# A change to a kernel

A Trainium2 kernel in raw Bass. Each change is traced through the code before it is run; then its result is given, and at the end why.

## The inputs

From the reference program:

~~~python
kernel_name = 'mk_gnn_preln_d4_gnn_r8_d1b04e'
~~~

The reference program's inputs, by name, type and shape:

~~~text
x: float32 [6250, 96]
src: int32 [206250]
dst: int32 [206250]
edge_attr_32: float32 [206250, 32]
edge_attr_96: float32 [206250, 96]
L0_gnn_W1: float32 [96, 192]
L0_gnn_b1: float32 [192]
L0_gnn_W2: float32 [192, 96]
L0_gnn_b2: float32 [96]
L0_gnn_eps: float32 [1]
L1_gnn_We: float32 [32, 96]
L1_gnn_be: float32 [96]
L1_gnn_W1: float32 [96, 96]
L1_gnn_b1: float32 [96]
L1_gnn_W2: float32 [96, 96]
L1_gnn_b2: float32 [96]
L1_gnn_gamma: float32 [96]
L1_gnn_beta: float32 [96]
L2_gnn_W_in: float32 [96, 96]
L2_gnn_b_in: float32 [96]
L2_gnn_gcn_W: float32 [3, 96, 96]
L2_gnn_gcn_b: float32 [3, 96]
L2_gnn_W_out: float32 [96, 96]
L2_gnn_b_out: float32 [96]
L3_gnn_W: float32 [3, 96, 96]
L3_gnn_att_src: float32 [3, 4, 24]
L3_gnn_att_dst: float32 [3, 4, 24]
L3_gnn_bias: float32 [3, 96]
~~~

## The kernel

This version passes the check below. Parts that the changes do not touch are left out, as marked.

~~~python
import concourse.bass as bass
from concourse import mybir
from contextlib import ExitStack
def gnn_kernel(nc, x, src, dst, edge_attr_32, edge_attr_96, L0_W1, L0_b1, L0_W2, L0_b2, L0_eps,
               L1_We, L1_be, L1_W1, L1_b1, L1_W2, L1_b2, L1_gamma, L1_beta,
               L2_W_in, L2_b_in, L2_gcn_W, L2_gcn_b, L2_W_out, L2_b_out,
               L3_W, L3_att_src, L3_att_dst, L3_bias, out):
    f32, i32, bf16, f16 = mybir.dt.float32, mybir.dt.int32, mybir.dt.bfloat16, mybir.dt.float16
    ALU, ACT, AX = mybir.AluOpType, mybir.ActivationFunctionType, mybir.AxisListType
    DVE, PE, SP, ACTE = (mybir.EngineType.DVE, mybir.EngineType.PE, mybir.EngineType.SP,
                         mybir.EngineType.Activation)
    ds = bass.ds
    P = 128
    N, D = x.shape
    E = src.shape[0]
    DE = edge_attr_32.shape[1]
    LAYERS, HEADS, C = L3_att_src.shape
    WT = D + HEADS
    NB = -(-N // P)
    Q = 4
    NG = -(-NB // Q)
    NBP = NG * Q
    FULL = N // P
    REST = N - FULL * P
    U = 8
    BT = P // HEADS
    TILES = -(-(-(-E // P) + NB) // BT) * BT
    STEPS = -(-TILES // P) * P
    GROUPS = TILES // U
    ITERS = GROUPS // 2
    UN = 4
    ROUNDS = GROUPS // UN
    BATCHES = TILES // BT
    BG = BT // U
# ... lines 35 to 38 left out
    EP = max(d for d in range(1, P + 1) if E % d == 0)
    EF = E // EP
# ... lines 41 to 46 stand in the diff
    PADS = NG
    RING = 10
    ROWS_OF_STRIP = 2
    STRIPS = -(-NB // ROWS_OF_STRIP)
    SORTED = -(-EF // P) * P
    CHUNKS = SORTED // P
    ROWS_TOGETHER = 5
    LANDINGS = EP // ROWS_TOGETHER
    EARLY = 2
    CHASE_RING = 5
    LO_BITS, TALLY_BITS = 13, 11
    PAIR_STEPS = 2 * STRIPS
# ... lines 59 to 64 stand in the diff
        def sb(name, shape, dt=f32):
            return ctx.enter_context(nc.sbuf_tensor("sb_" + name, shape, dt))
        def sem(name):
            return ctx.enter_context(nc.semaphore(name))
        def dram(name, shape, dt):
            return nc.dram_tensor(name, shape, dt, kind="Internal").ap()
        table = dram("feature_table", [NBP * P, D], f32)
        gat_table = dram("attention_table", [NBP * P, WT], f32)
        counts = dram("edge_counts", [PADS + 1, P, SRCS, WIDE], f16)
# ... lines 74 to 79 stand in the diff
        CUT = sb("CUT", [P, BATCHES, P + 1], bf16)
# ... lines 81 to 83 left out
        IDX = sb("IDX", [P, STEPS], i32)
# ... lines 85 to 94 stand in the diff
        cut_now = sb("cut_now", [P, P + 1], bf16)
# ... lines 96 to 98 left out
        ident = sb("ident", [P, P])
# ... lines 100 to 113 left out
        tiles_i = sb("tiles_i", [P, 3], i32)
        row_i = sb("row_i", [P, KC], i32)
# ... lines 116 to 123 stand in the diff
        zb, zT, hid = (a.rearrange("p (q a) -> p q a", q=2) for a in (
            HOT_flat[:, 7 * U * P:8 * U * P], EA_flat[:, 0:1024], G_flat[:, 8 * U * WT - 1024:8 * U * WT]))
        assert 4 * STEPS + P // BT * P <= 8 * U * P
        ring = G_flat[:, 0:RING * ROWS_OF_STRIP * WIDE // 2].bitcast(f16)\
# ... lines 128 to 139 left out
        src_k, place, alone, low = (a[:, 0:SORTED] for a in (H_flat, H_flat[:, 2 * STEPS:], ACC_flat, ACC_flat[:, STEPS:]))
# ... lines 141 to 144 left out
        win_i = [H_flat[:, n * STEPS:(n + 1) * STEPS].bitcast(i32) for n in range(2)]
        win_f = [H_flat[:, 2 * STEPS:3 * STEPS], G_flat[:, 0:STEPS]]
        ind = dabs = ACC_flat[:, 0:STEPS]
# ... lines 148 to 157 stand in the diff
        rel_row = HOT_flat[:, 3 * STEPS:3 * STEPS + STEPS // 2].bitcast(bf16).rearrange("p (c e) -> p c e", e=P)
        by_tile = HOT_flat[:, STEPS:STEPS + TILES].rearrange("p (b t) -> p b t", t=BT)
        by_tile16 = HOT_flat[:, 2 * STEPS:3 * STEPS].bitcast(bf16)[:, 0:TILES].rearrange("p (b t) -> p b t", t=BT)
# ... lines 161 to 174 left out
        sums = [ctx.enter_context(nc.psum_tensor(f"sums{j}", [P, 2, 512], f32)) for j in range(2)]
        lane_tiles = sb("lane_tiles", [P, 3, KC])
        psA, psB, psC, psD = (ctx.enter_context(nc.psum_tensor(f"ps{c}", [P, 512], f32)) for c in "ABCD")
        def row(n):
# ... lines 179 to 184 left out
        x_in, dst_in, const_in, weights_in = sem("x_in"), sem("dst_in"), sem("const_in"), sem("weights_in")
        src_in, places_in, zeros_ready, zeroed = sem("src_in"), sem("places_in"), sem("zeros_ready"), sem("zeroed")
# ... lines 187 to 192 stand in the diff
        rows_in, windows_in = sem("rows_in"), sem("windows_in")
        chain = sem("chain")
        var_ready, root_ready = sem("var_ready"), sem("root_ready")
        table_ready, table_stored = sem("table_ready"), sem("table_stored")
        feature_sums, feature_totals = sem("feature_sums"), sem("feature_totals")
        heads_in = sem("heads_in")
        idx_seen = sem("idx_seen")
        rel_ready = sem("rel_ready")
        cuts_product, cuts_copied = sem("cuts_product"), sem("cuts_copied")
        CUTS = [(q, c) for q in range(P // BT) for c in range(0, KC, 4)]
        rel_rows_made, rel_rows_stored = sem("rel_rows_made"), sem("rel_rows_stored")
        result_ready, out_done = sem("result_ready"), sem("out_done")
        NAMES = ["idx_ready", "attr_in0", "attr_in1", "hot_built", "rows_ready",
                 "seg_done", "acc_step", "ea_flipped", "ea_lifted", "ea_product", "summed",
                 "apart_made", "st_ready", "d_product", "row_in0", "row_in1", "row_in2", "row_in3",
                 "lane_step", "lane_ask", "lane_reply", "exponent", "exp_made",
# ... lines 209 to 215 stand in the diff
            "lifted", "taken", "hid_ready", "ea_lifted", "summed", "hot_built")} | {
# ... lines 217 to 226 stand in the diff
        spread |= {f"strip_in{s}": 16 * (FIRST_STRIPS[s] + NG // 2 * PAIR_STEPS // RING) for s in range(RING)}
# ... lines 228 to 239 stand in the diff
                                 "lane_ask": LANE_ASKS * BATCHES, "lane_reply": LANE_ASKS * BATCHES,
                                 "exponent": 2 * BATCHES, "exp_made": 2 * BATCHES}
                      | {n: GROUPS for n in ("st_ready", "d_product")} | {f"row_in{n}": 16 * GROUPS // 4 for n in range(4)},
# ... lines 243 to 260 left out
        def in_pairs(engine, body):
            with engine.Fori(0, NG // 2) as pair:
# ... lines 263 to 269 stand in the diff
                n = [a for a, _ in PLAN].index(name)
                self.base = {s: START.get(s, 0) + sum(MOVES[k].get(s, 0) for _, k in PLAN[:n]) for s in NAMES}
                self.gathered = GATHERED.get(name)
# ... lines 273 to 282 stand in the diff
                skip_runtime_bounds_check_because="the plan clips them")[1]
        def strip_count(t, pair, q):
            slot = (STRIPS + q) % RING
            nth = FIRST_STRIPS[slot] + q // RING
# ... lines 287 to 289 left out
        def _(sp):
            for to, of in ((src_rows, src), (dst_rows, dst)):
                sp.dma_start(to[0:ET - 1, :], of[0:(ET - 1) * P].rearrange("(r e) -> r e", e=P)).then_inc(rows_in, 16)
# ... lines 293 to 322 left out
            for r in range(P // DE):
                sp.dma_start(WE[r * DE:(r + 1) * DE, r, :], L1_We).then_inc(weights_in, 16)
            tables = [0]
            def store_table(to, of):
                tables[0] += 1
                sp.wait_ge(table_ready, tables[0])
                sp.dma_start(to.rearrange("(b p) d -> p b d", p=P), of).then_inc(table_stored, 16)
            def store_groups(t, to, of):
                by_block = to.rearrange("(b p) d -> p b d", p=P)
# ... lines 332 to 360 stand in the diff
                        n = min(ROWS_OF_STRIP, NB - ROWS_OF_STRIP * k)
                        sp.wait_ge(SEM["strip_read"], STRIPS * b + (t.base["strip_read"] + k + 1 - CHASE_RING))
                        sp.dma_start(chase_ring[:, k % CHASE_RING, 0:n, 0:columns],
                                     counts[ds(b, 1), :, ROWS_OF_STRIP * k:ROWS_OF_STRIP * k + n, 0:columns].squeeze(0))\
                          .then_inc(SEM[f"strip_in{k % CHASE_RING}"], 16)
                sp.wait_ge(due_ready, 1)
                with sp.Fori(0, NG // 2) as pair:
                    for half in range(2):
                        sp.wait_ge(landed, nc.sync.value_load(due[0:1, ds(2 * pair + half, 1)], min_val=1, max_val=LANDINGS))
# ... lines 370 to 372 left out
            def load_strips(t):
# ... lines 374 to 379 left out
                with sp.Fori(0, NG // 2) as pair:
                    for q in range(PAIR_STEPS):
                        slot, k = (STRIPS + q) % RING, q % STRIPS
                        n = min(ROWS_OF_STRIP, NB - ROWS_OF_STRIP * k)
                        sp.wait_ge(SEM["strip_read"], PAIR_STEPS * pair + (t.base["strip_read"] + STRIPS + q + 1 - RING))
                        sp.dma_start(ring[:, slot, 0:n, :], counts[ds(2 * pair + q // STRIPS, 1), :,
                                                                   ROWS_OF_STRIP * k:ROWS_OF_STRIP * k + n, :].squeeze(0))\
                          .then_inc(SEM[f"strip_in{slot}"], 16)
            def load_rows(t, l):
                sp.wait_ge(rel_ready, 3 + l)
                with sp.Fori(0, GROUPS // 4) as it:
                    for j in range(4):
                        sp.wait_ge(SEM["st_ready"], 4 * it + (t.base["st_ready"] + j - 3))
                        sp.dma_start(row_now[:, j, :], rel_rows[ds(4 * U * it + U * j, U), :].rearrange("t e -> (t e)")
# ... lines 394 to 399 stand in the diff
            chase_strips(Stage("L0sum"))
# ... lines 401 to 407 stand in the diff
            for l in range(LAYERS):
                store_groups(Stage(f"gat{l}"), gat_table, ACC)
                load_rows(Stage(f"attend{l}"), l)
            sp.wait_ge(rel_rows_stored, 16)
# ... lines 412 to 416 left out
        def _(pool):
# ... lines 418 to 428 left out
            def load_windows():
                pool.wait_ge(rows_in, 5 * 16)
                pool.wait_ge(plan_ready, 2)
                for n, rows in enumerate((src_rows, dst_rows)):
                    for c in range(KC):
                        pool.indirect_dma_start(win_i[n][:, c * P:(c + 1) * P], None, rows,
                                                bass.IndirectOffsetOnAxis(ap=row_i[:, c:c + 1], axis=0)).then_inc(windows_in, 16)
# ... lines 436 to 448 stand in the diff
                        for q in range(BG):
                            pool.wait_ge(SEM["seg_done"], 8 * it + (freed(t, 8) + BG * half + q + 1))
                            if q == 0:
                                pool.wait_ge(SEM["idx_ready"], 2 * it + (t.base["idx_ready"] + half + 1))
                            pool.sem_inc(idx_seen, 1)
# ... lines 454 to 494 left out
        def _(act):
# ... lines 496 to 520 left out
            for n, (q, c) in enumerate(CUTS):
                act.wait_ge(cuts_product, n + 1)
                to = CUT[:, 4 * c + q:min(4 * (c + 4), BATCHES):4, 0:P]
                nc.scalar.activation(to, (psA, psB, psC, psD)[n % 4][:, 0:to.shape[1] * P].rearrange("p (b e) -> p b e", e=P),
                                     ACT.Copy, scale=-BIG).then_inc(cuts_copied, 1)
            def hot_of(t, to, k, n, slots, place=0):
                act.wait_ge(SEM["seg_done"], n + (freed(t, slots) + 1))
                act.wait_ge(SEM["hot_built"], n + t.base["hot_built"])
                for c in range(U):
                    last = nc.scalar.activation(apart[place][:, c, :], iota_row[:, :], ACT.Abs,
                                                bias=REL_neg[place][:, ds(k + c, 1)])
                last.then_inc(SEM["apart_made"], 1)
                act.wait_ge(SEM["apart_made"], n + (t.base["apart_made"] + 1))
                nc.scalar.activation(HOT[:, to, :, :], apart[place], ACT.Relu, bias=1.0, scale=-1.0)\
                  .then_inc(SEM["hot_built"], 1)
            root(stat[:, 1, :], stat[:, 0, :])
            act.wait_ge(rel_ready, 1)
            with act.Fori(0, ROUNDS) as it:
# ... lines 539 to 544 stand in the diff
            t = Stage("L1")
            def lift_attrs(half, at):
                act.wait_ge(SEM["ea_flipped"], at)
# ... lines 548 to 568 stand in the diff
# ... lines 569 to 572 left out
            for l in range(LAYERS):
# ... lines 574 to 587 left out
                def batch(it, half, more=True):
                    nxt, n = BG * (1 - half), BG * (half + 1)
# ... lines 590 to 602 left out
        def _(pe):
# ... lines 604 to 698 left out
            def segment_group(t, it, unroll, n, hot, slot, width):
                bank = sums[n % 2]
                pe.wait_ge(SEM["acc_step"], unroll * U * it + (t.base["acc_step"] + U * (n - 1)))
                for k in range(U):
# ... lines 703 to 714 stand in the diff
                    pe.wait_ge(SEM["sums_taken"], n + (t.base["sums_taken"] - 1))
                    for k in range(STRIPS):
                        slot = k % CHASE_RING
                        pe.wait_ge(SEM[f"strip_in{slot}"], 16 * STRIPS // CHASE_RING * n
# ... lines 719 to 742 left out
            def spread_stage(t):
# ... lines 744 to 757 left out
                def pair_of_sums(pair, first):
                    for q in range(PAIR_STEPS):
                        half, k, slot = 1 - q // STRIPS, q % STRIPS, (STRIPS + q) % RING
# ... lines 761 to 770 left out
                for k in range(STRIPS):
                    pe.wait_ge(SEM[f"strip_in{k % RING}"], t.base[f"strip_in{k % RING}"] + 16 * (k // RING + 1))
                    strip(0, k, k % RING, banks_of[1][0:2], [True, False])
                pe.wait_ge(SEM["strip_read"], t.base["strip_read"] + STRIPS)
                pe.sem_inc(SEM["virtual_made"], 1)
                pair_of_sums(0, True)
                with pe.Fori(1, NG // 2) as pair:
# ... lines 778 to 784 stand in the diff
            t = Stage("L1")
            def attr_product(half, attr_at, g1, g0):
                half %= 2
                pe.wait_ge(SEM[f"attr_in{half}"], attr_at)
                pe.wait_ge(SEM["ea_lifted"], t.base["ea_lifted"] + g0)
                for q in range(2):
                    last = nc.tensor.transpose(psA[:, q * P:(q + 1) * P], EA[:, half, q * P:(q + 1) * P], ident[:, :])
                last.then_inc(SEM["ea_flipped"], 1)
                pe.wait_ge(SEM["ea_lifted"], t.base["ea_lifted"] + g1)
                pe.wait_ge(SEM["summed"], t.base["summed"] + g0 * 2)
                for q in range(2):
# ... lines 796 to 816 stand in the diff
                nc.tensor.matmul(psB[:, n * D:(n + 1) * D], ones[:, :], HOT[:, 0, n, 0:D],
                                 start=True, stop=True).then_inc(feature_totals, 1)
            dense_stage(Stage("in"), W_IN)
            for l in range(LAYERS):
                dense_stage(Stage(f"gcn{l}"), W_GCN + l)
                pe.wait_ge(SEM["taken"], Stage(f"gcn{l}").end["taken"])
                spread_stage(Stage(f"gcnsum{l}"))
                pe.wait_ge(SEM["sums_taken"], Stage(f"gcnsum{l}").end["sums_taken"])
            dense_stage(Stage("out"), W_OUT)
            for l in range(LAYERS):
                dense_stage(Stage(f"gat{l}"), W_GAT + l)
                t2 = Stage(f"attend{l}")
                def logits(it, n):
# ... lines 830 to 832 left out
                    bank, at = (psA, psB)[n // BG % 2], n % BG * U * part
# ... lines 834 to 889 left out
        def _(dve):
            done = [0]
            v = nc.vector
            def link(ins):
                done[0] += 1
                ins.then_inc(chain, 1)
                dve.wait_ge(chain, done[0])
# ... lines 897 to 1051 left out
            v.tensor_copy(row_i[:, :], late_row).then_inc(plan_ready, 1)
            link(v.tensor_tensor(by_chunk[2], by_chunk[1], ident[:, :].unsqueeze(1).broadcast_to([P, KC, P]), ALU.mult))
            link(v.tensor_reduce(block_row, by_chunk[2], AX.X, ALU.add))
            link(v.tensor_scalar(tile_row, tile_row, float(P), None, ALU.mult))
# ... lines 1056 to 1065 stand in the diff
            link(v.tensor_copy(WTS[:, W_IN:W_OUT + 1, :], psA[0:D, 0:5 * D].rearrange("p (w d) -> p w d", w=5)))
# ... lines 1067 to 1156 left out
            link(v.tensor_scalar(FORE[:, :, P:P + HEADS], prior, -1.0, BIG, ALU.add, ALU.mult))
# ... lines 1158 to 1198 stand in the diff
                    use(g, banks[half][:, 0:Q * D].rearrange("p (b d) -> p b d", b=Q)).then_inc(SEM["taken"], 1)
# ... lines 1200 to 1216 left out
            def whole(bank):
# ... lines 1218 to 1260 left out
            def take_sums(t):
# ... lines 1262 to 1266 left out
                def use(n, half, g, blocks_of=Q):
# ... lines 1268 to 1273 left out
                    to = ACC[:, ds(Q * g, blocks_of), 0:D]
# ... lines 1275 to 1289 left out
                for n in range(NG - 2, NG):
# ... lines 1291 to 1297 stand in the diff
            link(v.scalar_tensor_tensor(X[:, :, :], H[:, :, :], epsp[:, 0:1], X[:, :, :], ALU.mult, ALU.add))
            link(v.tensor_tensor(X[:, :, :], X[:, :, :], over_blocks(row(R_L0B2)), ALU.add))
            dve.wait_ge(rel_rows_stored, 16)
            rows = H[:, 0:NB, :]
            for n in range(PARTS - 1):
# ... lines 1303 to 1327 stand in the diff
            by_feature = H[:, 0:NB, :].rearrange("p b d -> p d b")
# ... lines 1329 to 1348 left out
            def prepare_hop(l, t):
                def prepare(g):
                    part = ds(Q * g, Q)
                    into, agg = H[:, part, :], ACC[:, part, 0:D]
                    if l == 0:
                        return v.tensor_scalar(into, into, 0.0, None, ALU.max)
                    def hop_step(ins, n):
                        ins.then_inc(SEM["hop_step"], 1)
                        dve.wait_ge(SEM["hop_step"], 2 * g + (t.base["hop_step"] + n))
                    hop_step(v.tensor_tensor(agg, agg, dinv[:, part].unsqueeze(2).broadcast_to([P, Q, D]), ALU.mult), 1)
                    hop_step(v.tensor_tensor(agg, agg, row(R_GCNB + l - 1).broadcast_to([P, Q, D]), ALU.add), 2)
                    return v.scalar_tensor_tensor(into, agg, 0.0, into, ALU.max, ALU.add)
# ... lines 1361 to 1380 left out
            take(t, lambda g, p: v.tensor_tensor(X[:, ds(Q * g, Q), :], p, X[:, ds(Q * g, Q), :], ALU.add),
                 prepare=prepare_hop(LAYERS, t))
            normalise()
            for l in range(LAYERS):
# ... lines 1385 to 1401 left out
                        link(v.tensor_tensor(DD[:, :, :], DD[:, :, :], DDP[:, :, s, :], ALU.subtract))
# ... lines 1403 to 1409 stand in the diff
                link(v.memset(ACC[:, :, :], 0.0))
# ... lines 1411 to 1414 left out
                top, worth = LW[:, 1, 0:P], lone[0:1, 4:8]
# ... lines 1416 to 1599 left out
~~~

## The check

Each version is built for the chip and then run in the instruction-level simulator with its race detector on. The run must end, and the outputs must be finite and agree with the reference within bounds. A version can fail by a data race, a semaphore race, a deadlock, NaN or inf, wrong values, a read of memory that it has not written, or a refusal by the build. The simulator fills memory that was never written with NaN and refuses most reads of bytes that still belong to an earlier tile.

## Change 1, to the kernel above

~~~diff
--- before.py
+++ after.py
@@ -41,6 +41,12 @@
     ET = -(-E // P)
     REM = E - (ET - 1) * P
     KC = -(-STEPS // P)
+    LOADS = -(-ET // U)
+    LAST_LOAD = ET - (LOADS - 1) * U
+    LAG = -(-(NB - 1) // U)
+    RING0, RING1, SIX = 10, 12, 6
+    SIXES = -(-LOADS // SIX)
+    ROUNDS1 = (LOADS - 2) // RING1
     WIDE = Q * P
     SRCS = 64
     LOCAL = SRCS * WIDE
@@ -59,6 +65,8 @@
     assert BATCHES % 2 == 0 and GROUPS % UN == 0 and UN == BG == 4 and STEPS <= 4 * 512 and 0 < REM < P
     assert NG % 2 == 1 and NBP - NB == Q - 1 and PAIR_STEPS % RING == 0 and NB < SRCS - SORTED // WIDE and NB * P + EP <= NG * WIDE
     assert STRIPS % CHASE_RING == 0 and EP % ROWS_TOGETHER == 0 and 26 - LO_BITS + TALLY_BITS <= 24 and EF < 1 << TALLY_BITS
+    assert LOADS % 2 == 0 and LOADS <= GROUPS and 1 < LAST_LOAD < U and LAG + 2 <= RING0 and RING1 - LAG <= SIX and SIXES <= 2 * ROUNDS1 + 2
+    assert ET + NB - 1 <= TILES and LOADS - 1 >= RING0 and RING1 == 2 * SIX
     assert SORTED < LOCAL and (PADS + 1) * P * LOCAL < 1 << 26 and SORTED <= 1 << 11
     ctx = ExitStack()
     with ctx:
@@ -74,6 +82,7 @@
         src_rows = dram("src_rows", [ET, P], i32)
         dst_rows = dram("dst_rows", [ET, P], i32)
         rel_rows = dram("rel_rows", [STEPS, P], bf16)
+        src_cols = dram("src_cols", [P, SIXES * SIX * U], i32)
         X = sb("X", [P, NBP, D])
         H = sb("H", [P, NBP, D])
         ACC = sb("ACC", [P, NBP, WT])
@@ -85,10 +94,11 @@
         REL = sb("REL", [P, STEPS], bf16)
         OUT = sb("OUT", [P, STEPS], bf16)
         EB = sb("EB", [65, STEPS], i32)
-        HOT = sb("HOT", [P, 8, U, P])
-        G = sb("G", [P, 8, U, WT])
+        HG = sb("HG", [P, 8 * U * P + 8 * U * WT])
+        HOT = HG[:, 0:8 * U * P].rearrange("p (s k n) -> p s k n", s=8, k=U)
+        G = HG[:, 8 * U * P:8 * U * (P + WT)].rearrange("p (s k d) -> p s k d", s=8, k=U)
         EA = sb("EA", [P, 2, U * D])
-        NOW = sb("NOW", [P, 2, BT], i32)
+        NOW = sb("NOW", [P, 2, max(BT, SIX * U)], i32)
         SB = sb("SB", [P, P])
         LW = sb("LW", [P, 4, P + HEADS])
         scales = sb("scales", [P, HEADS])
@@ -116,8 +126,8 @@
         due = sb("due", [1, NG - 1], i32)
         H_flat = H[:, :, :].rearrange("p b d -> p (b d)")
         ACC_flat = ACC[:, :, :].rearrange("p b d -> p (b d)")
-        G_flat = G[:, :, :, :].rearrange("p s k d -> p (s k d)")
-        HOT_flat = HOT[:, :, :, :].rearrange("p s k n -> p (s k n)")
+        G_flat = HG[:, 8 * U * P:8 * U * (P + WT)]
+        HOT_flat = HG[:, 0:8 * U * P]
         EA_flat = EA[:, :, :].rearrange("p a b -> p (a b)")
         ST = [EA_flat[:, n * U * P // 2:(n + 1) * U * P // 2].bitcast(bf16).rearrange("p (k e) -> p k e", k=U) for n in range(2)]
         spare = 2 * STEPS
@@ -148,10 +158,18 @@
         first = ACC_flat[:, STEPS:2 * STEPS]
         keep = ACC_flat[:, 2 * STEPS:3 * STEPS]
         block_of = G_flat[:, STEPS:2 * STEPS]
-        apart = [HOT[:, 2, :, :], H_flat[:, 0:U * P].rearrange("p (k n) -> p k n", k=U)]
+        apart = [a[:, 0:U * P].rearrange("p (k n) -> p k n", k=U) for a in (EA_flat, H_flat)]
         row_now = H_flat[:, U * P + TILES:U * P + TILES + 4 * U * P // 2].bitcast(bf16).rearrange("p (b a) -> p b a", b=4)
         assert U * P + TILES + 4 * U * P // 2 <= 3 * STEPS
-        REL_neg = [HOT_flat[:, 3 * U * P:3 * U * P + TILES], H_flat[:, U * P:U * P + TILES]]
+        REL_neg = [HOT_flat[:, 2 * U * P:2 * U * P + TILES], H_flat[:, U * P:U * P + TILES]]
+        at0, at1 = 2 * U * P + TILES, 2 * U * P
+        ring0 = HG[:, at0:at0 + RING0 * U * (D + 1)].rearrange("p (t d) -> p t d", d=D + 1)
+        ring1 = HG[:, at1:at1 + RING1 * U * D].rearrange("p (t d) -> p t d", d=D)
+        cols_now = HG[:, at1 + RING1 * U * D:at1 + RING1 * U * D + SIXES * SIX * U].bitcast(i32)
+        assert at0 + RING0 * U * (D + 1) <= 8 * U * P + spare and at1 + RING1 * U * D + SIXES * SIX * U <= 8 * U * (P + WT)
+        src_tiles, src_turning = H_flat[:, 0:KC * P].bitcast(i32), H_flat[:, STEPS:STEPS + KC * P]
+        src_turned = H_flat[:, 2 * STEPS:2 * STEPS + KC * P].bitcast(i32)
+        assert KC * P <= STEPS and SIXES * SIX * U <= KC * P
         begins, ends, chained = (H_flat[:, n * STEPS:(n + 1) * STEPS] for n in range(3))
         starts = HOT_flat[:, 0:STEPS]
         rel_of, kept = (HOT_flat[:, n * STEPS:(n + 1) * STEPS].rearrange("p (c e) -> p c e", e=P) for n in range(1, 3))
@@ -187,6 +205,9 @@
         slots_ready, scattered, landed = sem("slots_ready"), [sem(f"scattered{n}") for n in range(2)], sem("landed")
         keys_sorted, keys_turned, due_ready = sem("keys_sorted"), sem("keys_turned"), sem("due_ready")
         parts_ready = sem("parts_ready")
+        attr_in = [sem(f"attr_in_ring{n}") for n in range(RING0)]
+        tiles_loaded, tiles_cast, tiles_turned = sem("tiles_loaded"), sem("tiles_cast"), sem("tiles_turned")
+        cols_made, cols_stored, cols_in = sem("cols_made"), sem("cols_stored"), sem("cols_in")
         iota_done, consts_done = sem("iota_done"), sem("consts_done")
         setup_operand, setup_product = sem("setup_operand"), sem("setup_product")
         plan_ready = sem("plan_ready")
@@ -209,7 +230,7 @@
                  "strip_read", "sums_made", "sums_added", "sums_taken", "front_built", "front_made", "front_taken", "virtual_ready",
                  "virtual_made",
                  "prepared", "staged", "flipped", "lifted", "hid_product", "hid_ready", "made", "taken", "scored", "hop_step", "part_step"]
-        NAMES += [f"strip_in{n}" for n in range(RING)] + [f"tile_in{n}" for n in range(UN)]
+        NAMES += [f"strip_in{n}" for n in range(RING)]
         SEM = {n: sem(n) for n in NAMES}
         START = {"seg_done": 8, "acc_step": 2 * U, "flipped": 2, "made": 2, "strip_read": RING} | {n: 2 for n in (
             "sums_made", "sums_taken", "front_made", "front_taken")} | {n: 1 for n in (
@@ -217,10 +238,9 @@
             "st_ready": 4, "d_product": 2}
         LANE_STEPS, LANE_ASKS = 22, 5
         HEAD_STEPS, HEAD_ASKS = 11, 4
-        gather = {"idx_ready": GROUPS // 2}
+        gather = {"idx_ready": SIXES}
         segment = {"apart_made": GROUPS, "hot_built": GROUPS, "seg_done": GROUPS, "acc_step": TILES}
         PARTED = PARTS + 1
-        tiles = {f"tile_in{n}": ROUNDS * U * 16 for n in range(UN)}
         FIRST_STRIPS = [len(range(s, STRIPS, RING)) for s in range(RING)]
         spread = {n: NG for n in ("sums_made", "sums_added", "sums_taken", "front_built")}
         spread |= {"virtual_made": 1, "virtual_ready": 1, "strip_read": NG * STRIPS}
@@ -228,12 +248,12 @@
         chase = {n: NG for n in ("sums_made", "sums_added", "sums_taken", "front_built", "front_made", "front_taken")}
         chase |= {"virtual_ready": 1, "strip_read": NG * STRIPS}
         chase |= {f"strip_in{s}": 16 * NG * STRIPS // CHASE_RING for s in range(CHASE_RING)}
-        attrs = {"attr_in0": ITERS * U * 16, "attr_in1": ITERS * U * 16, "rows_ready": GROUPS}
+        attrs = {"attr_in0": LOADS // 2 * 16, "attr_in1": (LOADS // 2 + 1) * 16, "rows_ready": LOADS}
         dense = {n: NG for n in ("prepared", "staged", "flipped", "lifted", "made", "taken")}
         MOVES = {
-            "sum_attr": segment | tiles,
-            "sum_relu": gather | segment | attrs | {"ea_flipped": GROUPS, "ea_lifted": GROUPS,
-                                                    "ea_product": 2 * GROUPS, "summed": 2 * GROUPS},
+            "sum_attr": segment,
+            "sum_relu": gather | segment | attrs | {"ea_flipped": LOADS, "ea_lifted": LOADS,
+                                                    "ea_product": 2 * LOADS, "summed": 2 * LOADS},
             "spread": spread,
             "chase": chase,
             "attend": segment | {"idx_ready": BATCHES, "rows_ready": GROUPS, "lane_step": LANE_STEPS * BATCHES,
@@ -263,7 +283,7 @@
                 body(2 * pair, 0)
                 body(2 * pair + 1, 1)
             body(NG - 1, 0)
-        GATHERED = {name: [sem(f"gathered{slot}_{name}") for slot in range(UN if kind != "attend" else 8)]
+        GATHERED = {name: [sem(f"gathered{slot}_{name}") for slot in range(SIX if kind != "attend" else 8)]
                     for name, kind in PLAN if "idx_ready" in MOVES[kind]}
         class Stage:
             def __init__(self, name):
@@ -273,10 +293,13 @@
                 self.end = {s: self.base[s] + MOVES[PLAN[n][1]].get(s, 0) for s in NAMES}
         def freed(t, slots):
             return t.base["seg_done"] - slots
-        def firsts(k, n, engine):
+        def places(ring, k, n, engine):
+            row, top = (32, RING0 * U - 1) if ring is ring0 else (0, RING1 * U - 1)
             return nc.values_load_multi_w_load_instructions(
-                EB[32:33, ds(k, n)], engines=(engine,), min_val=0, max_val=E - P,
+                EB[row:row + 1, ds(k, n)], engines=(engine,), min_val=0, max_val=top,
                 skip_runtime_bounds_check_because="the plan clips them")[1]
+        def tiles_of(attr, first, n):
+            return attr[ds(P * first, P * n), :].rearrange("(k p) d -> p k d", p=P)
         def blocks(k, n, engine):
             return nc.values_load_multi_w_load_instructions(
                 EB[64:65, ds(k, n)], engines=(engine,), min_val=0, max_val=NB - 1,
@@ -332,29 +355,41 @@
                 with sp.Fori(0, NG) as g:
                     sp.wait_ge(SEM["taken"], g + (t.base["taken"] + 1))
                     sp.dma_start(by_block[:, ds(Q * g, Q), :], of[:, ds(Q * g, Q), :]).then_inc(table_stored, 16)
-            def load_attrs(t, attr, width, freed):
-                at, name = t.base[freed], SEM[freed]
-                for half in range(2):
-                    e = firsts(half * U, U, SP)
-                    for n in range(U):
-                        sp.dma_start(EA[:, half, n * width:(n + 1) * width],
-                                     attr[ds(e[n], P), :]).then_inc(SEM[f"attr_in{half}"], 16)
-                with sp.Fori(1, ITERS) as it:
-                    e = firsts(2 * U * it, 2 * U, SP)
+            def load_ends(to, attr, arrived):
+                full = ET - 1 - U * (LOADS - 1)
+                sp.dma_start(to[:, 0:full, :], tiles_of(attr, U * (LOADS - 1), full)).then_inc(arrived, 16)
+                sp.dma_start(to[:, full, :], attr[E - P:E, :]).then_inc(arrived, 16)
+            def load_attrs(t, attr):
+                to = [EA[:, half, 0:U * DE].rearrange("p (k d) -> p k d", k=U) for half in range(2)]
+                def load(g, half):
+                    sp.dma_start(to[half], tiles_of(attr, U * g, U)).then_inc(SEM[f"attr_in{half}"], 16)
+                def emptied(g):
+                    sp.wait_ge(SEM["ea_flipped"], g + (t.base["ea_flipped"] - 1))
+                load(0, 0)
+                load(1, 1)
+                with sp.Fori(1, LOADS // 2 - 1) as pair:
                     for half in range(2):
-                        sp.wait_ge(name, 2 * it + (at + half - 1))
-                        for n in range(U):
-                            sp.dma_start(EA[:, half, n * width:(n + 1) * width],
-                                         attr[ds(e[half * U + n], P), :]).then_inc(SEM[f"attr_in{half}"], 16)
+                        emptied(2 * pair + half)
+                        load(2 * pair + half, half)
+                emptied(LOADS - 2)
+                load(LOADS - 2, 0)
+                emptied(LOADS - 1)
+                load_ends(to[1], attr, SEM["attr_in1"])
             def load_tiles(t, attr):
-                with sp.Fori(0, ROUNDS) as it:
-                    for half in range(2):
-                        e = firsts(UN * U * it + 2 * U * half, 2 * U, SP)
-                        for j in range(2 * half, 2 * half + 2):
-                            sp.wait_ge(SEM["seg_done"], UN * it + (freed(t, UN) + j + 1))
-                            for n in range(U):
-                                sp.dma_start(G[:, j, n, 0:D], attr[ds(e[j % 2 * U + n], P), :])\
-                                  .then_inc(SEM[f"tile_in{j}"], 16)
+                def emptied(g):
+                    sp.wait_ge(SEM["seg_done"], g + (t.base["seg_done"] + LAG + 1 - RING0))
+                def load(g, slot):
+                    emptied(g)
+                    sp.dma_start(ring0[:, U * slot:U * (slot + 1), 0:D], tiles_of(attr, U * g, U)).then_inc(attr_in[slot], 16)
+                whole = (LOADS - 1) // RING0
+                with sp.Fori(0, whole) as it:
+                    for slot in range(RING0):
+                        load(RING0 * it + slot, slot)
+                for g in range(RING0 * whole, LOADS - 1):
+                    load(g, g % RING0)
+                emptied(LOADS - 1)
+                slot = (LOADS - 1) % RING0
+                load_ends(ring0[:, U * slot:U * (slot + 1), 0:D], attr, attr_in[slot])
             def chase_strips(t):
                 def load(b, columns):
                     for k in range(STRIPS):
@@ -394,6 +429,7 @@
                                      .partition_broadcast(P)).then_inc(SEM[f"row_in{j}"], 16)
             sp.wait_ge(rel_rows_made, 1)
             sp.dma_start(rel_rows.rearrange("(c p) e -> p c e", p=P), rel_row).then_inc(rel_rows_stored, 16)
+            sp.wait_ge(rel_rows_stored, 16)
             sp.wait_ge(table_ready, 1)
             load_tiles(Stage("L0"), edge_attr_96)
             sp.wait_ge(SEM["seg_done"], Stage("L0").end["seg_done"])
@@ -401,7 +437,7 @@
             tables[0] += 1
             store_table(table, ACCF)
             sp.wait_ge(table_stored, STORED[0])
-            load_attrs(Stage("L1"), edge_attr_32, DE, "ea_flipped")
+            load_attrs(Stage("L1"), edge_attr_32)
             for l in range(LAYERS):
                 sp.wait_ge(SEM["taken"], Stage(f"gcn{l}").base["taken"] + 1)
                 load_strips(Stage(f"gcnsum{l}"))
@@ -436,13 +472,19 @@
             def row_of(to, index, rows, landed):
                 pool.indirect_dma_start(to, None, rows, bass.IndirectOffsetOnAxis(ap=index, axis=0)).then_inc(landed, 16)
             def sums_of(t):
-                with pool.Fori(0, ROUNDS) as it:
-                    for pair in range(UN // 2):
-                        pool.wait_ge(SEM["idx_ready"], UN // 2 * it + (t.base["idx_ready"] + pair + 1))
-                        pool.sem_inc(idx_seen, 1)
-                        for n in range(2 * U):
-                            slot = 2 * pair + n // U
-                            row_of(G[:, slot, n % U, 0:D], NOW[:, pair, n:n + 1], table, t.gathered[slot])
+                def rows(g, six, slot, tiles):
+                    pool.wait_ge(SEM["seg_done"], g + (t.base["seg_done"] + LAG + 1 - RING1))
+                    if slot % SIX == 0:
+                        pool.wait_ge(SEM["idx_ready"], six + (t.base["idx_ready"] + 1))
+                    pool.sem_inc(idx_seen, 1)
+                    for n in range(tiles):
+                        at = slot % SIX * U + n
+                        row_of(ring1[:, U * slot + n, :], NOW[:, slot // SIX, at:at + 1], table, t.gathered[slot % SIX])
+                with pool.Fori(0, ROUNDS1) as it:
+                    for slot in range(RING1):
+                        rows(RING1 * it + slot, 2 * it + slot // SIX, slot, U)
+                for g in range(RING1 * ROUNDS1, LOADS):
+                    rows(g, g // SIX, g % RING1, U if g < LOADS - 1 else LAST_LOAD)
             def attention_rows(t):
                 with pool.Fori(0, BATCHES // 2) as it:
                     for half in range(2):
@@ -539,6 +581,17 @@
                 for j in range(UN):
                     hot_of(Stage("L0"), j % 2, UN * U * it + U * j, UN * it + j, 2)
             root(dinv[:, :], dinv[:, :])
+            act.wait_ge(rows_in, 5 * 16)
+            act.wait_ge(parts_ready, 1)
+            full = ET // P * P
+            act.dma_start(src_tiles[:, 0:full].rearrange("p (c e) -> p c e", e=P),
+                          src_rows[0:full, :].rearrange("(c t) e -> t c e", t=P)).then_inc(tiles_loaded, 16)
+            act.dma_start(src_tiles[0:ET - full, full:full + P], src_rows[full:ET, :]).then_inc(tiles_loaded, 16)
+            act.wait_ge(cols_made, 1)
+            act.dma_start(src_cols, src_turned[:, 0:SIXES * SIX * U]).then_inc(cols_stored, 16)
+            act.wait_ge(cols_stored, 16)
+            act.wait_ge(landed, LANDINGS)
+            act.dma_start(cols_now, src_cols).then_inc(cols_in, 16)
             act.wait_ge(const_in, 14 * 16)
             lift_mlp(Stage("L0mlp"), 2, 0)
             root(stat[:, 1, :], stat[:, 0, :])
@@ -548,21 +601,26 @@
                 half %= 2
                 nc.scalar.activation(EA[:, half, U * DE:U * DE + 2 * P], psA[:, 0:2 * P], ACT.Copy)\
                   .then_inc(SEM["ea_lifted"], 1)
-            def relu(half, at):
+            def relu(slot, at):
                 act.wait_ge(SEM["summed"], at)
-                nc.scalar.activation(G[:, half, :, 0:D], G[:, half, :, 0:D], ACT.Relu).then_inc(SEM["rows_ready"], 1)
+                rows = ring1[:, ds(U * slot, U), :]
+                nc.scalar.activation(rows, rows, ACT.Relu).then_inc(SEM["rows_ready"], 1)
+            def turn(g, half, slot, lifts=True, hots=True, relus=True):
+                if lifts:
+                    lift_attrs(half + 1, g + (t.base["ea_flipped"] + 2))
+                if hots:
+                    hot_of(t, 1 - half, U * g + U, g + 1, 2, place=1)
+                if relus:
+                    relu(slot, 2 * g + (t.base["summed"] + 2))
             act.wait_ge(rel_ready, 2)
             lift_attrs(0, t.base["ea_flipped"] + 1)
-            hot_of(t, 0, 0, 0, 2)
-            def attr_round(it, slots):
-                for j in slots:
-                    lift_attrs(j + 1, UN * it + (t.base["ea_flipped"] + j + 2))
-                    hot_of(t, (j + 1) % 2, UN * U * it + U * (j + 1), UN * it + (j + 1), 2)
-                    relu(j, 2 * UN * it + (t.base["summed"] + 2 * j + 2))
-            with act.Fori(0, ROUNDS - 1) as it:
-                attr_round(it, range(UN))
-            attr_round(ROUNDS - 1, range(UN - 1))
-            relu(UN - 1, t.end["summed"])
+            hot_of(t, 0, 0, 0, 2, place=1)
+            with act.Fori(0, ROUNDS1) as it:
+                with act.Fori(0, RING1 // SIX) as part:
+                    for n in range(SIX):
+                        turn(RING1 * it + SIX * part + n, n % 2, SIX * part + n)
+            for g in range(RING1 * ROUNDS1, GROUPS):
+                turn(g, g % 2, g % RING1, g + 1 < LOADS, g + 1 < GROUPS, g < LOADS)
             lift_mlp(Stage("L1mlp"), 1, 2)
             root(HOT[:, 0, 1, 0:D], HOT[:, 0, 1, 0:D])
             for name in ["in"] + [f"gcn{l}" for l in range(LAYERS)] + ["out"]:
@@ -703,12 +761,24 @@
                     last = nc.tensor.matmul(bank[:, k // 4, k % 4 * width:(k % 4 + 1) * width],
                                             HOT[:, hot, k, :], G[:, slot, k, 0:width], start=True, stop=True)
                 last.then_inc(SEM["seg_done"], 1)
+            def sum_steps(t, g, half, ring, width):
+                place = places(ring, U * g, U, PE)
+                pe.wait_ge(SEM["acc_step"], U * g + (t.base["acc_step"] - U))
+                pe.wait_ge(SEM["hot_built"], g + (t.base["hot_built"] + 1))
+                for k in range(U):
+                    last = nc.tensor.matmul(sums[half][:, k // 4, k % 4 * width:(k % 4 + 1) * width], HOT[:, half, k, :],
+                                            ring[:, ds(place[k], 1), 0:width].squeeze(1), start=True, stop=True)
+                last.then_inc(SEM["seg_done"], 1)
             def tile_sums(t, width):
-                with pe.Fori(0, ROUNDS) as it:
-                    for j in range(UN):
-                        pe.wait_ge(SEM["hot_built"], UN * it + (t.base["hot_built"] + j + 1))
-                        pe.wait_ge(SEM[f"tile_in{j}"], 16 * U * it + (t.base[f"tile_in{j}"] + 16 * U))
-                        segment_group(t, it, UN, j, j % 2, j, width)
+                whole = (LOADS - 1) // RING0
+                with pe.Fori(0, whole) as it:
+                    for slot in range(RING0):
+                        pe.wait_ge(attr_in[slot], 16 * it + 16)
+                        sum_steps(t, RING0 * it + slot, slot % 2, ring0, width)
+                for g in range(RING0 * whole, GROUPS):
+                    if g < LOADS:
+                        pe.wait_ge(attr_in[g % RING0], 16 * (g // RING0 + (1 if g < LOADS - 1 else 2)))
+                    sum_steps(t, g, g % 2, ring0, width)
             banks_of = [(sums[0][:, 0], sums[0][:, 1], sums[1][:, 0], sums[1][:, 1]), (psA, psB, psC, psD)]
             def chase_stage(t):
                 def total(n, half, columns):
@@ -778,7 +848,12 @@
                     pair_of_sums(pair, False)
             tile_sums(Stage("L0"), D + 1)
             pe.wait_ge(SEM["acc_step"], Stage("L0").end["acc_step"])
-            pe.wait_ge(parts_ready, 1)
+            pe.wait_ge(tiles_cast, 1)
+            for c in range(KC):
+                last = nc.tensor.transpose(sums[c // 8][:, c // 4 % 2, c % 4 * P:(c % 4 + 1) * P],
+                                           src_turning[:, c * P:(c + 1) * P], ident[:, :])
+            last.then_inc(tiles_turned, 1)
+            pe.wait_ge(cols_made, 1)
             chase_stage(Stage("L0sum"))
             pe.wait_ge(SEM["front_taken"], Stage("L0sum").end["front_taken"])
             mlp_stage(Stage("L0mlp"), 2, W_L0A, W_L0C)
@@ -796,21 +871,19 @@
                     nc.tensor.matmul((psB, psC)[q][:, 0:4 * D], EA[:, half, U * DE + q * P:U * DE + (q + 1) * P],
                                      WE[:, :, :].rearrange("p a b -> p (a b)"), start=True, stop=True)\
                       .then_inc(SEM["ea_product"], 1)
-            def attr_round(it, slots):
-                for j in slots:
-                    nxt = j + 1
-                    attr_product(nxt, 16 * U * UN // 2 * it + (t.base[f"attr_in{nxt % 2}"] + 16 * U * (nxt // 2 + 1)),
-                                 UN * it + nxt + 1, UN * it + nxt)
-                    relu_sum(it, j)
-            def relu_sum(it, j):
-                pe.wait_ge(SEM["hot_built"], UN * it + (t.base["hot_built"] + j + 1))
-                pe.wait_ge(SEM["rows_ready"], UN * it + (t.base["rows_ready"] + j + 1))
-                segment_group(t, it, UN, j, j % 2, j, D)
-            attr_product(0, t.base["attr_in0"] + 16 * U, 1, 0)
-            with pe.Fori(0, ROUNDS - 1) as it:
-                attr_round(it, range(UN))
-            attr_round(ROUNDS - 1, range(UN - 1))
-            relu_sum(ROUNDS - 1, UN - 1)
+            def turn(g, half, nth, products=True, rows=True):
+                if products:
+                    attr_product(half + 1, 16 * nth + t.base[f"attr_in{1 - half}"], g + 2, g + 1)
+                if rows:
+                    pe.wait_ge(SEM["rows_ready"], g + (t.base["rows_ready"] + 1))
+                sum_steps(t, g, half, ring1, D)
+            attr_product(0, t.base["attr_in0"] + 16, 1, 0)
+            whole = (LOADS - 2) // UN
+            with pe.Fori(0, whole) as it:
+                for j in range(UN):
+                    turn(UN * it + j, j % 2, UN // 2 * it + ((j + 1) // 2 + 1))
+            for g in range(UN * whole, GROUPS):
+                turn(g, g % 2, (g + 1) // 2 + (2 if g + 1 == LOADS - 1 else 1), g + 1 < LOADS, g < LOADS)
             mlp_stage(Stage("L1mlp"), 1, W_L11, W_L12)
             for n in range(2):
                 pe.wait_ge(feature_sums, 1 + n)
@@ -1056,10 +1129,19 @@
             link(v.tensor_scalar(late_row, tile_row, float(E - P), None, ALU.min))
             link(v.tensor_tensor(late_row, tile_row, late_row, ALU.subtract))
             link(v.tensor_scalar(block_row, block_row, float(P), -1.0, ALU.mult, ALU.add))
+            v.tensor_copy(EB[64:65, :], block_of[64:65, :]).then_inc(plan_ready, 1)
+            link(v.tensor_scalar(ind, first, float(ET - 1), None, ALU.min))
+            for at, tiles_held, scale, bits in ((32, RING0 * U, 1639, 17), (0, RING1 * U, 683, 16)):
+                assert all(n * scale >> bits == n // tiles_held for n in range(ET)) and ET * scale < 1 << 24
+                line = slice(at, at + 1)
+                link(v.tensor_scalar(keep[line, :], ind[line, :], float(scale), None, ALU.mult))
+                link(v.tensor_copy(EB[line, :], keep[line, :]))
+                link(v.tensor_scalar(EB[line, :], EB[line, :], bits, None, right))
+                link(v.tensor_copy(keep[line, :], EB[line, :]))
+                link(v.scalar_tensor_tensor(keep[line, :], keep[line, :], -float(tiles_held), ind[line, :], ALU.mult, ALU.add))
+                link(v.tensor_copy(EB[line, :], keep[line, :]))
             link(v.tensor_scalar(first, first, float(P), None, ALU.mult))
             link(v.tensor_scalar(ind, first, float(E - P), None, ALU.min))
-            v.tensor_copy(EB[32:33, :], ind[32:33, :])
-            v.tensor_copy(EB[64:65, :], block_of[64:65, :]).then_inc(plan_ready, 1)
             link(v.tensor_tensor(keep, first, ind, ALU.subtract))
             link(v.tensor_scalar(keep, keep, iota_col[:, 0:1], None, ALU.is_le))
             ask(v.memset(plan[:, 7:8], 0.0))
@@ -1158,41 +1240,18 @@
             dve.wait_ge(x_in, 32)
             dve.wait_ge(const_in, 14 * 16)
             normalise()
-            v.memset(G[:, 0:UN, :, D:D + 1], 1.0).then_inc(table_ready, 1)
             dve.wait_ge(cuts_copied, len(CUTS))
+            v.memset(ring0[:, :, D:D + 1], 1.0).then_inc(table_ready, 1)
             v.tensor_scalar(REL_neg[0], REL[:, 0:TILES], -1.0, None, ALU.mult).then_inc(rel_ready, 1)
             link(v.memset(ACC[:, :, :], 0.0))
-            def add_up(t, it, unroll, n, width):
-                b = blocks(unroll * U * it + U * n, U, DVE)
-                dve.wait_ge(SEM["seg_done"], unroll * it + (t.base["seg_done"] + n + 1))
+            def add_up(t, g, half, width):
+                b = blocks(U * g, U, DVE)
+                dve.wait_ge(SEM["seg_done"], g + (t.base["seg_done"] + 1))
                 for k in range(U):
                     to = ACC[:, ds(b[k], 1), 0:width].squeeze(1)
-                    v.tensor_tensor(to, to, sums[n % 2][:, k // 4, k % 4 * width:(k % 4 + 1) * width], ALU.add)\
+                    v.tensor_tensor(to, to, sums[half][:, k // 4, k % 4 * width:(k % 4 + 1) * width], ALU.add)\
                      .then_inc(SEM["acc_step"], 1)
-                    dve.wait_ge(SEM["acc_step"], unroll * U * it + (t.base["acc_step"] + U * n + k + 1))
-            def sum_stage(t, width, prepare, gathers=True):
-                def ready(it, j):
-                    if prepare:
-                        prepare(it, j)
-                def sources(it, pair):
-                    v.tensor_copy(NOW[:, pair, 0:2 * U], IDX[:, ds(UN * U * it + 2 * U * pair, 2 * U)])\
-                     .then_inc(SEM["idx_ready"], 1)
-                def turn(it, slots):
-                    for j in slots:
-                        if j < UN - 1:
-                            ready(it, j + 1)
-                        else:
-                            ready(it + 1, 0)
-                        add_up(t, it, UN, j, width)
-                        if gathers and j % 2 and len(slots) == UN:
-                            sources(it + 1, j // 2)
-                for pair in range(UN // 2 if gathers else 0):
-                    sources(0, pair)
-                ready(0, 0)
-                with dve.Fori(0, ROUNDS - 1) as it:
-                    turn(it, range(UN))
-                turn(ROUNDS - 1, range(UN - 1))
-                add_up(t, ROUNDS - 1, UN, UN - 1, width)
+                    dve.wait_ge(SEM["acc_step"], U * g + (t.base["acc_step"] + k + 1))
             def take(t, use, banks=(psD, psC), prepare=None):
                 def use_group(g, half):
                     dve.wait_ge(SEM["made"], g + (t.base["made"] + 1))
@@ -1291,7 +1350,9 @@
                     use(n, n % 2, n - 1)
                 dve.wait_ge(SEM["sums_taken"], t.end["sums_taken"])
             t0 = Stage("L0")
-            sum_stage(t0, D + 1, None, gathers=False)
+            with dve.Fori(0, ROUNDS) as it:
+                for j in range(UN):
+                    add_up(t0, UN * it + j, j % 2, D + 1)
             root(v.tensor_scalar(dinv[:, :], ACC[:, :, D], 1.0, None, ALU.add))
             link(v.reciprocal(dinv[:, :], dinv[:, :]))
             link(v.tensor_scalar(epsp[:, :], epsp[:, :], 1.0, None, ALU.add))
@@ -1303,25 +1364,49 @@
                 link(v.tensor_copy(row_parts[:, :, n, :], rows))
                 link(v.tensor_tensor(rows, rows, row_parts[:, :, n, :], ALU.subtract))
             v.tensor_copy(row_parts[:, :, PARTS - 1, :], rows).then_inc(parts_ready, 1)
+            dve.wait_ge(tiles_loaded, 32)
+            v.tensor_copy(src_turning, src_tiles).then_inc(tiles_cast, 1)
+            dve.wait_ge(tiles_turned, 1)
+            for c in range(0, KC * P, 512):
+                n = min(512, KC * P - c)
+                last = v.tensor_copy(src_turned[:, c:c + n], sums[c // 1024][:, c // 512 % 2, 0:n])
+            last.then_inc(cols_made, 1)
             dve.wait_ge(zeroed, 16 * NG)
             chase_sums(Stage("L0sum"))
             take(Stage("L0mlp"), lambda g, p: v.tensor_tensor(X[:, ds(Q * g, Q), :], p, X[:, ds(Q * g, Q), :], ALU.add),
                  banks=(psD, psD))
+            dve.wait_ge(cols_stored, 16)
             normalise()
             link(v.tensor_tensor(ACCF, H[:, :, :], over_blocks(row(R_BE)), ALU.add))
             v.memset(plan[:, 7:8], 0.0).then_inc(table_ready, 1)
             dve.wait_ge(table_stored, STORED[0])
             link(v.tensor_copy(ACCF, H[:, :, :]))
-            v.tensor_scalar(REL_neg[0], REL[:, 0:TILES], -1.0, None, ALU.mult).then_inc(rel_ready, 1)
+            v.tensor_scalar(REL_neg[1], REL[:, 0:TILES], -1.0, None, ALU.mult).then_inc(rel_ready, 1)
             t1 = Stage("L1")
-            def add_product(it, j):
-                dve.wait_ge(t1.gathered[j], 16 * U * it + 16 * U)
+            def add_product(g, nth, slot, at):
+                dve.wait_ge(t1.gathered[slot], 16 * U * nth + (16 * (U if not isinstance(g, int) or g < LOADS - 1 else LAST_LOAD)))
                 for q in range(2):
-                    dve.wait_ge(SEM["ea_product"], 2 * UN * it + (t1.base["ea_product"] + 2 * j + q + 1))
-                    v.tensor_tensor(G[:, j, 4 * q:4 * q + 4, 0:D], G[:, j, 4 * q:4 * q + 4, 0:D],
-                                    (psB, psC)[q][:, 0:4 * D].rearrange("p (k d) -> p k d", k=4), ALU.add)\
+                    dve.wait_ge(SEM["ea_product"], 2 * g + (t1.base["ea_product"] + q + 1))
+                    rows = ring1[:, ds(U * at + 4 * q, 4), :]
+                    v.tensor_tensor(rows, rows, (psB, psC)[q][:, 0:4 * D].rearrange("p (k d) -> p k d", k=4), ALU.add)\
                      .then_inc(SEM["summed"], 1)
-            sum_stage(t1, D, add_product)
+            def sources(six, half):
+                v.tensor_copy(NOW[:, half, 0:SIX * U], cols_now[:, ds(SIX * U * six, SIX * U)]).then_inc(SEM["idx_ready"], 1)
+            dve.wait_ge(cols_in, 16)
+            sources(0, 0)
+            sources(1, 1)
+            add_product(0, 0, 0, 0)
+            with dve.Fori(0, ROUNDS1) as it:
+                for n in range(RING1):
+                    nxt = n + 1
+                    add_product(RING1 * it + nxt, 2 * it + nxt // SIX, nxt % SIX, nxt % RING1)
+                    if n % SIX == SIX - 2:
+                        sources(2 * it + (n // SIX + 2), n // SIX)
+                    add_up(t1, RING1 * it + n, n % 2, D)
+            for g in range(RING1 * ROUNDS1, GROUPS):
+                if g + 1 < LOADS:
+                    add_product(g + 1, (g + 1) // SIX, (g + 1) % SIX, (g + 1) % RING1)
+                add_up(t1, g, g % 2, D)
             take(Stage("L1mlp"), lambda g, p: v.tensor_tensor(
                 H[:, ds(Q * g, Q), :], p, row(R_L1B2).broadcast_to([P, Q, D]), ALU.add), banks=(psD, psD))
             hot0, hot1 = HOT[:, 0, 0, 0:D], HOT[:, 0, 1, 0:D]
@@ -1403,7 +1488,7 @@
                 dve.wait_ge(table_stored, STORED[1 + l])
                 v.tensor_scalar(REL_neg[1], REL[:, 0:TILES], -1.0, None, ALU.mult).then_inc(rel_ready, 1)
                 def sources(it, half):
-                    v.tensor_copy(NOW[:, half, :], IDX[:, ds(2 * BT * it + BT * half, BT)])\
+                    v.tensor_copy(NOW[:, half, 0:BT], IDX[:, ds(2 * BT * it + BT * half, BT)])\
                      .then_inc(SEM["idx_ready"], 1)
                 for half in range(2):
                     sources(0, half)
~~~

### Trace

1. The diff, hunk by hunk.
- Constants: LOADS, LAG, RING0=10, RING1=12, SIX=6, ROUNDS1, plus asserts.
- Storage: DRAM `src_cols`; HOT and G become views of one tensor `HG`; NOW is widened to 48 columns.
- Views: `apart[0]` moves to EA; `REL_neg[0]` moves to HOT words 2·U·P onward; `ring0`, `ring1` and `cols_now` lie across HG; `src_tiles`, `src_turning` and `src_turned` lie in H.
- Semaphores: `attr_in[10]`, `tiles_*` and `cols_*` are new; `tile_in` goes; the totals in MOVES change.
- SP: whole-tile loads, and a new wait on `rel_rows_stored`.
- Pool: gathers per original tile into `ring1`.
- ACT: source tile loads, column store and reload, new turns.
- PE: `sum_steps` with a register-held place, and source transposes into `sums`.
- DVE: EB rows 32 and 0 become ring places; the ones memset moves after `cuts_copied` and covers `ring0`; new source copies and a new L1 loop.

2. Sizes. `P // BT` with BT = P//HEADS gives HEADS, and the names give DE=32 and D=96. HEADS=4 matches BATCHES and the CUT use with stride 4, so WT=100. The asserts NG odd, NBP-NB=3, PAIR_STEPS%10=0 and NB below 64 leave NB=49 for this size (NG=13, STRIPS=25). LAG=ceil(48/8)=6. H_flat has 52·96=4992 words, which must hold 3·STEPS. The assert U·P+TILES+2048 <= 3·STEPS together with the `ring0` assert leads to STEPS=1664 and TILES=1600 or 1664. SBUF growth is 2·16·4=128 bytes for NOW, so no space sum is needed.

3. Can a ring slot be overwritten early? A tile t is used at step at most t+48 (the last tile also at the clipped steps after that, but no load follows it). Load g-12 holds tiles up to 8(g-12)+7, whose last step is in group g-6. Pool waits for `seg_done >= g + base + LAG + 1 - RING1`, which is base+g-5: group g-6 is complete. For RING0 the wait is base+g-3 for load g-10, whose last group is g-4. Both close. Step i uses a tile at most i, so load g suffices for group g.

4. Place arithmetic. n·1639>>17 stands for n//80: at n=80k-1 the product is below k·131072 while k<34. n·683>>16 stands for n//96 until k is about 21, n about 2000. Both are asserted for n<ET. The intermediates are below 2^24, so exact in fp32. EB rows start at partitions 32 and 0. PE reads row 32 only after `attr_in[0]`, which follows `table_ready`, which DVE increments after the EB links. Closed.

5. Source transposes. Does ACT overwrite live H? It waits for `parts_ready`, attached to the last copy out of H. Tiles c=0..12 go to `sums[c//8][:, c//4%2]`; for c=12 that is sums[1], bank 1, column 0. DVE reads c=1536 as sums[1][:,1,0:128]: the same place. Partitions without a row in the last chunk hold earlier finite floats read as integers; they land in columns from ET on, which no gather uses. PE waits for the end of `acc_step` before writing and for `cols_made` before the chase reuses the banks. DVE waits for `cols_stored` before `normalise` rewrites H. Whether the chase itself puts anything in H is in left-out lines.

6. L1 gathers. `gathered[slot]` gets 128 per group; DVE waits 128·(g//6)+128, or 16·LAST_LOAD for the last. Group g+6 is issued only after seg_done base+g+1, hence after that wait, so no later DMA fills the count. `sources` at n=4 rewrites NOW half 0 after `add_product` waited for group 12·it+5; at n=10 half 1 after group 12·it+11. Pool's group 12 needs idx_ready 3, which n=4 gives. No cycle.

7. Number of `sources` calls: 2 + 2·ROUNDS1, against MOVES' `idx_ready: SIXES`. The assert allows SIXES below that. For LOADS=192, ROUNDS1=15 and both are 32. For LOADS=194 they would be 34 and 33, and `cols_now` would be overrun by 48 columns. LOADS is not worked out here, so this stays open.

8. Edge attributes. `load_ends` adds 32 to `attr_in1`: loads 1,3,...,LOADS-3 give LOADS/2-1 increments and the end gives two, total LOADS/2+1, as MOVES says. PE's last wait is (LOADS-1)//2+2 = LOADS/2+1. Closed. For L0 the last slot waits for one extra 16, also matching.

9. Now the new writes of the ones column:
`dve.wait_ge(cuts_copied, len(CUTS))`
`v.memset(ring0[:, :, D:D + 1], 1.0).then_inc(table_ready, 1)`.
With TILES=1600, at0=2048+1600=3648. The words written are 3744+97k for k=0..79, up to 11407. Words below 8192 are HOT. The earlier memset touched only G. Who still uses HOT there? `rel_row = HOT_flat[:, 3 * STEPS:3 * STEPS + STEPS // 2]` is words 4992..5823. k=13 gives 3744+1261=5005, inside; k=13..21 all hit it. With TILES=1664 the start shifts by 64 and hits remain.

10. Who reads `rel_row`? SP: `sp.wait_ge(rel_rows_made, 1)`, then `sp.dma_start(rel_rows..., rel_row).then_inc(rel_rows_stored, 16)`. The diff adds `sp.wait_ge(rel_rows_stored, 16)` before `table_ready` and `load_tiles`, so SP's own loads into `ring0` are safe. Does that wait also hold DVE? No: it holds SP, and the memset is what produces `table_ready`, upstream of SP's next wait. DVE's waits around it are `x_in`, `const_in` and `cuts_copied`. The last is incremented by ACT after PE's `cuts_product`; neither depends on the store's completion. DVE's printed wait `dve.wait_ge(rel_rows_stored, 16)` stands only after L0, just before the row parts.

11. Could timing close it? The Trainium skill's DMA page says that only the full completion count shows that a DMA has finished, and that the engines run independently. `normalise()` takes time but orders nothing against SP's store. So the DMA read and the DVE write of the same words are unordered; if the write lands first, relative positions in `rel_rows` become 1.0 bits as well. A wait in left-out DVE lines could order them, but the later printed wait suggests none.

12. Other moved views. `REL_neg[0]` at 2048..3647 is below `ring0` and is written after `cuts_copied`, clear of `rel_row`. `apart[0]` in EA is read before L1 loads EA, since SP waits for the L0 end of `seg_done`. Earlier users of EA in setup are in left-out lines.

13. Weighing. Rings, counts, places and transposes close. The open count of step 7 depends on E and would be met in L1. The unordered memset over `rel_row` comes before L0 begins and holds on any size that the asserts admit. The forecast is a data race between the DVE memset of `ring0` and SP's store of `rel_row`.

Verdict before the run: it fails with a data race (chance of passing: 27 in 100).

### Result

The version failed with a data race.

~~~text
RaceCondition: Single-core race (core 0)
WRITE(sb_HG) without proper synchronization with prior op READ(sb_HG) that updates rel_rows_stored to 16, but this WRITE only waited on rel_rows_stored >= 0. The prior op is SDMA packets on HWDGE queue of SP (qSPDynamicHW) engines 0,1,2,3,4,5,6,7,8,9,10,11,12,13,14,15 (#35 on engine 0).
Prior Instruction I-89 :  SP DMACopy wait:S[rel_rows_made]>=1 out=[dt.bfloat16@rel_rows_set:[[128, 128], [16384, 13], [1, 128]]] in=[dt.bfloat16@sb_HG_set+9984:[[29184, 128], [128, 13], [1, 128]]] queue=qSPDynamicHW mode=Copy oob_is_err=True cce_op=AluOpType.bypass single_packet=False ant_dge_precooked=True  update:S[rel_rows_stored]+=16
Current Instruction I-25443 : DVE Memset wait:S[cuts_copied]>=16 out=[dt.float32@sb_HG_set+3808:[[14592, 128], [97, 80]]] mode=Const constant=1065353216  update:S[table_ready]++1
~~~

## Trying a fix

Steps 9 to 11 found it: I-25443, the `ring0` memset from word 3808, overlaps the `rel_row` words that SP's I-89 reads from bf16 offset 9984. It waits for `cuts_copied` but not for `rel_rows_stored`, so DVE needs the latter at 16 first.

~~~diff
--- before.py
+++ after.py
@@ -1242,4 +1242,5 @@
             normalise()
             dve.wait_ge(cuts_copied, len(CUTS))
+            dve.wait_ge(rel_rows_stored, 16)
             v.memset(ring0[:, :, D:D + 1], 1.0).then_inc(table_ready, 1)
             v.tensor_scalar(REL_neg[0], REL[:, 0:TILES], -1.0, None, ALU.mult).then_inc(rel_ready, 1)
~~~

The full count of 16 puts the memset after every read of `rel_row`. SP issues that store before it waits for `table_ready`, so no cycle arises from the printed lines. The message gives TILES = 1664; the asserts then leave LOADS at 200 or 202, for which SIXES and the `sources` calls are both 34, closing step 7. What remains is a hidden overlap with setup, scatter or chase buffers in left-out lines. Chance of passing: 73 in 100.

The patched version passed the check.

The run confirms that waiting for the full count before the memset removes the race, and the check found no second fault; the patched version was not run on a chip. It cures the fault and keeps the whole change. It gives up only the overlap of SP's store with the memset and the work behind it. DVE's later wait on `rel_rows_stored` before the row parts now adds nothing, and no other printed place needs the same mend.

## Why change 1 failed

The deciding rule is in the message, and the Trainium skill's DMA page agrees: only the full 16 shows that a DMA is done. Before the change the memset wrote G alone, which shares no word with `rel_row` in HOT, so DVE needed no wait there. A chip could be harmed too: a late read would store halves of 1.0 as positions in `rel_rows`.

The trace in hindsight. Steps 9 to 11 decided it, naming both instructions and the missing DVE wait. That absence rested partly on left-out DVE lines; the message confirms it with "only waited on rel_rows_stored >= 0".

Step 9, "The words written are 3744+97k for k=0..79, up to 11407": these figures and "k=13..21" are right only for the TILES=1600 that the step assumed. TILES is 1664, so the start is 3808, the last word 11471, and the hits are k = 13 to 20. Step 12, "`REL_neg[0]` at 2048..3647": it ends at 3711, still below `ring0`.

Step 7's doubt closes: TILES = 1664 and NB = 49 put ET at 1584 to 1615, and the asserts on LOADS and LAST_LOAD leave LOADS at 200 or 202. ROUNDS1 is then 16, and both counts are 34. Step 5's leftovers are finite in any case: the printed subtractions into `rows` wrote those words of H, and `src_tiles` reads them as int32.

To carry over. When a view is moved or widened over a shared buffer, list every DMA still reading those words and check that a compute engine's new write is ordered after that DMA is done, for example by a wait of its own engine for the full count or through a semaphore that another engine raises after such a wait; a wait on the issuing queue alone does not hold another engine.
